# A change to a kernel

A Trainium2 kernel in raw Bass. Each change is traced through the code before it is run; then its result is given, and at the end why.

## The inputs

From the reference program:

~~~python
kernel_name = 'mk_gnn_ffn_d2_gnn_r32_1cc710'
~~~

The reference program's inputs, by name, type and shape:

~~~text
x: float32 [3125, 256]
src: int32 [50000]
dst: int32 [50000]
edge_weight: float32 [50000]
L0_gnn_weight: float32 [256, 256]
L0_gnn_bias: float32 [256]
L0_ffn_W_gat: float32 [256, 16]
L0_ffn_att_src: float32 [4, 4]
L0_ffn_att_dst: float32 [4, 4]
L0_ffn_b_gat: float32 [16]
L0_ffn_ln_gamma: float32 [16]
L0_ffn_ln_beta: float32 [16]
L0_ffn_W1: float32 [4, 256, 512]
L0_ffn_b1: float32 [4, 512]
L0_ffn_W2: float32 [4, 512, 256]
L0_ffn_b2: float32 [4, 256]
L0_ffn_edge_index: int32 [2, 32768]
L1_gnn_W1: float32 [256, 256]
L1_gnn_as1: float32 [4, 64]
L1_gnn_ad1: float32 [4, 64]
L1_gnn_b1: float32 [256]
L1_gnn_W2: float32 [256, 256]
L1_gnn_as2: float32 [4, 64]
L1_gnn_ad2: float32 [4, 64]
L1_gnn_b2: float32 [256]
L1_gnn_WN: float32 [256, 256]
L1_gnn_asN: float32 [4, 64]
L1_gnn_adN: float32 [4, 64]
L1_gnn_bN: float32 [256]
L1_ffn_Wr: float32 [256, 8]
L1_ffn_br: float32 [8]
L1_ffn_W1: float32 [8, 256, 512]
L1_ffn_b1: float32 [8, 512]
L1_ffn_W2: float32 [8, 512, 256]
L1_ffn_b2: float32 [8, 256]
L1_ffn_gamma: float32 [256]
L1_ffn_beta: float32 [256]
~~~

## The kernel

This version passes the check below. Parts that the changes do not touch are left out, as marked.

~~~python
from contextlib import ExitStack
import concourse.bass as bass
from concourse import mybir
P = 128
N = 3125
D = 256
E = 50000
EG = 32768
NT = (N + P - 1) // P
LAST = N - (NT - 1) * P
ET = 4
# ... lines 12 to 17 stand in the diff
LN_EPS = 1e-5
BIG = 1e30
ALU = mybir.AluOpType
ACT = mybir.ActivationFunctionType
AX = mybir.AxisListType
F32 = mybir.dt.float32
BF16 = mybir.dt.bfloat16
I32 = mybir.dt.int32
def chunks_for(edges):
    worst = (edges + NT * (CH - 1)) // CH
    return -(-worst // UNROLL) * UNROLL
NCH = chunks_for(E)
NCHG = chunks_for(EG)
class Chain:
    def __init__(self, eng, sem):
        self.eng, self.sem, self.n, self.base, self.i, self.per = eng, sem, 0, 0, None, 0
    def enter(self, i, per):
        self.i, self.per, self.base, self.n = i, per, self.base + self.n, 0
    def leave(self, trips):
        assert self.n == self.per, (self.n, self.per)
        self.i, self.base, self.n = None, self.base + self.per * trips, 0
    def next(self, ins):
        ins.then_inc(self.sem, 1)
        self.n += 1
        at = self.base + self.n
        self.eng.wait_ge(self.sem, at if self.i is None else self.i * self.per + at)
def setup(nc, block, m, x_in):
    made, loaded, zeroed, iotas = m.sem("const_made"), m.sem("x_loaded"), m.sem("x_zeroed"), m.sem("iota_made")
    steps = m.sem("setup_steps")
    @block.gpsimd
    def _(pool):
        nc.gpsimd.memset(m.ident[:, :], 0.0).then_inc(made, 1)
        nc.gpsimd.memset(m.before[:, :], 1.0).then_inc(made, 1)
        nc.gpsimd.iota(m.iota_i[:, :], pattern=[[1, P]], base=0, channel_multiplier=0).then_inc(iotas, 1)
        nc.gpsimd.iota(m.iota_c[:, :], pattern=[[1, NCH]], base=0, channel_multiplier=0).then_inc(iotas, 1)
        nc.gpsimd.iota(m.pid_i[:, :], pattern=[[1, 2]], base=0, channel_multiplier=1).then_inc(iotas, 1)
        pool.wait_ge(made, 2)
        nc.gpsimd.affine_select(out=m.ident[:, :], in_=m.ident[:, :], compare_op=ALU.not_equal, fill=1.0, base=0,
                                pattern=[[-1, P]], channel_multiplier=1).then_inc(made, 1)
        nc.gpsimd.affine_select(out=m.before[:, :], in_=m.before[:, :], compare_op=ALU.is_gt, fill=0.0, base=0,
                                pattern=[[1, P]], channel_multiplier=-1).then_inc(made, 1)
        pool.wait_ge(made, 4)
    @block.vector
    def _(dve):
        nc.vector.memset(m.x[:, NT - 1, :], 0.0).then_inc(zeroed, 1)
        nc.vector.memset(m.ones[:, :], 1.0)
        dve.wait_ge(iotas, 3)
        nc.vector.tensor_copy(m.iota[:, :], m.iota_i[:, :])
        nc.vector.tensor_copy(m.iotac[:, :], m.iota_c[:, :])
        nc.vector.tensor_copy(m.pid[:, :], m.pid_i[:, :]).then_inc(steps, 1)
        dve.wait_ge(steps, 1)
        nc.vector.tensor_scalar(m.dummy[:, 0:1], m.pid[:, 0:1], float(P * ET * NCH), None, ALU.add)
        nc.vector.tensor_scalar(m.dummy[:, 1:2], m.pid[:, 0:1], float(P * ET * NCHG), None, ALU.add)
        nc.vector.tensor_tensor(m.lower[:, :, :], m.iota[:, 0:8].unsqueeze(1).to_broadcast([P, 8, 8]),
                                m.iota[:, 0:8].unsqueeze(2).to_broadcast([P, 8, 8]), ALU.is_lt).then_inc(steps, 1)
        dve.wait_ge(steps, 2)
    @block.sync
    def _(sp):
        sp.dma_start(m.x[:, 0:NT - 1, :], x_in[0:(NT - 1) * P, :].rearrange("(t p) d -> p t d", p=P)).then_inc(loaded, 16)
        sp.wait_ge(zeroed, 1)
        sp.dma_start(m.x[0:LAST, NT - 1, :], x_in[(NT - 1) * P:N, :]).then_inc(loaded, 16)
        sp.wait_ge(loaded, 32)
def sort_edges(nc, block, m, name, key_in, val_in, w_in, nch, rec_dram, rec, bucket, trip_count):
    edges = key_in.shape[0]
    fc = 400 if edges == E else 256
    pf = edges // fc
    assert pf * fc == edges and fc % COPIES == 0
    ncol = nch * ET
    dummy = P * ncol
    half = COPIES // 2
    trips = fc // COPIES
    loaded, cleared, rec_filled, passed = (m.sem(f"{name}_{s}") for s in ("loaded", "cleared", "recfilled", "passed"))
    steps, ends, sums, placed, staged, back = (m.sem(f"{name}_{s}") for s in ("steps", "ends", "sums", "placed", "staged", "back"))
    sent = [m.dma_sem(f"{name}_sent{s}") for s in range(2)]
    key, hi, val = m.sort_key[:, 0:fc], m.sort_hi[:, 0:fc], m.sort_val[:, 0:fc]
    w, lo_f, val_f = m.sort_w[:, 0:fc], m.sort_lo_f[:, 0:fc], m.sort_val_f[:, 0:fc]
    lo_i, place, row = m.sort_lo[:, 0:fc], m.sort_place[:, 0:fc], m.sort_row[:, 0:fc]
    mask = m.work[:, 10000:15000].bitcast(BF16)[:, 0:NT * fc].rearrange("p (b f) -> p b f", b=NT)
    count = m.work[:, 0:NT * fc].rearrange("p (b f) -> p b f", b=NT)
# ... lines 97 to 101 left out
    parts = m.work[:, 0:COPIES * 3 * ncol].rearrange("p (k c) -> p k c", k=COPIES)
    @block.sync
    def _(sp):
# ... lines 105 to 109 left out
        for k in range(COPIES):
            sp.dma_start(rec_dram[k][0:dummy, :].rearrange("(p c) k -> p (c k)", p=P), m.work[:, 0:3 * ncol]).then_inc(rec_filled, 16)
# ... lines 112 to 116 left out
    def _(pe):
        pe.wait_ge(ends, 1)
        nc.tensor.matmul(ps_before, m.before[:, :], own, start=True, stop=True)
        nc.tensor.matmul(ps_total, m.ones[:, :], own, start=True, stop=True).then_inc(sums, 1)
    @block.vector
    def _(dve):
# ... lines 123 to 127 left out
        nc.vector.memset(m.work[:, 0:3 * ncol], 0.0).then_inc(cleared, 1)
# ... lines 129 to 136 left out
        flat = m.work[:, 10000:15000].bitcast(BF16)[:, 0:NT * fc]
        chain.next(nc.vector.tensor_tensor_scan(m.work[:, 0:NT * fc], m.ones[:, 0:1].to_broadcast([P, NT * fc]), flat,
# ... lines 139 to 148 left out
        chain.next(nc.vector.tensor_tensor_scan(cend, m.ones[:, 0:NT], nchunk, 0.0, ALU.mult, ALU.add))
# ... lines 150 to 162 left out
        cmp = m.work[:, 0:NT * nch].rearrange("p (c b) -> p c b", b=NT)
# ... lines 164 to 173 left out
        def stage(at, s):
            for q, column in enumerate((lo_f, val_f, w)):
                nc.vector.tensor_scalar(m.stage_rec[s][:, :, q], column[:, bass.ds(at, half)], 0.0, None, ALU.add)
            nc.vector.tensor_scalar(m.stage_row[s][:, :], row[:, bass.ds(at, half)], 0.0, None, ALU.add).then_inc(staged, 1)
        for s in range(2):
            stage(half * s, s)
        with dve.Fori(1, trips) as i:
            for s in range(2):
                dve.wait_ge(sent[s], i * (half * 16))
                stage(i * COPIES + half * s, s)
# ... lines 184 to 186 left out
        chain.next(nc.vector.tensor_copy(m.small[:, 0:1], m.ones[:, 0:1]))
# ... lines 188 to 203 left out
def norm_rows(nc, block, m, name, src, dst, tiles=NT):
    steps, var_ready, std_ready = m.sem(f"{name}_steps"), m.sem(f"{name}_var"), m.sem(f"{name}_std")
    square = m.work[:, 0:tiles * D].rearrange("p (t d) -> p t d", t=tiles)
# ... lines 207 to 225 left out
def project(nc, block, m, name, w_in, width, src, table, att_src=None, att_dst=None, keep_t=None):
# ... lines 227 to 249 left out
    def _(act):
        act.sem_inc(turned_sb, 1)
        with act.Fori(0, trips) as i:
            for j in range(GN):
                act.wait_ge(turned, i * GN + 1)
                nc.scalar.copy(xs[j][:, :], src[:, i * GN + j, :]).then_inc(staged, 1)
            for j in range(GN):
                act.wait_ge(turned, i * GN + j + 2)
                act.wait_ge(done, i * GN + 1)
                nc.scalar.copy(xt[j][:, :, :], ps_t[j]).then_inc(turned_sb, 1)
                if keep_t is not None:
                    nc.scalar.copy(keep_t[:, :, bass.ds(i * (GN * P) + j * P, P)], ps_t[j]).then_inc(turned_sb, 1)
    per = 2 if keep_t is not None else 1
    @block.tensor
    def _(pe):
        pe.sem_inc(turned, 1)
        pe.sem_inc(done, 1)
        with pe.Fori(0, trips) as i:
            for j in range(GN):
                pe.wait_ge(staged, i * GN + j + 1)
                pe.wait_ge(turned_sb, i * (GN * per) + (max(0, j - TB + 1) * per + 1))
                for k in range(2):
                    ins = nc.tensor.transpose(ps_t[j][:, k, :], xs[j][:, k * P:(k + 1) * P], m.ident[:, :])
                ins.then_inc(turned, 1)
            for j in range(GN):
# ... lines 275 to 277 left out
                for k in range(2):
                    ins = nc.tensor.matmul(ps_h[j], xt[j][:, k, :], wt[:, k, :], start=k == 0, stop=k == 1)
                ins.then_inc(done, 1)
    @block.vector
    def _(dve):
# ... lines 283 to 286 left out
        with dve.Fori(0, trips) as i:
            chain.enter(i, 0 if att_src is None else 2 * GN)
            for j in range(GN):
# ... lines 290 to 297 left out
                nc.vector.tensor_scalar(heads[:, :, dh], m.ones[:, 0:HEADS], 1.0, None, ALU.mult)
# ... lines 299 to 312 left out
def sum_edges(nc, block, m, name, table, rec, bucket, trip_count, nch):
# ... lines 314 to 317 left out
    nrec = ET * 3
    least, most = trip_bounds(nch)
    @block.vector
    def _(dve):
        def stage(c, s, first):
            nc.vector.tensor_scalar(m.stage[s][:, :, :].rearrange("p t k -> p (t k)"), rec[:, bass.ds(c * nrec, nrec)], 0.0, None, ALU.add).then_inc(copied, 1)
            dve.wait_ge(copied, c + 1)
            nc.vector.tensor_copy(m.stage_idx[s][:, :], m.stage[s][:, :, 1]).then_inc(staged, 1)
            for t in range(ET):
                ins = nc.vector.tensor_scalar(m.hot[s][:, t, :], m.iota[:, :], m.stage[s][:, t, 0:1], m.stage[s][:, t, 2:3],
                                              ALU.is_equal, ALU.mult)
            ins.then_inc(hot, 1)
        def take(c, s):
            b = dve.value_load(bucket[0:1, bass.ds(c, 1)], min_val=0, max_val=NT)
            dve.wait_ge(summed, c + 1)
            dve.wait_ge(taken, c + 1)
            nc.vector.tensor_tensor(m.acc[:, b, 0:D], m.acc[:, b, 0:D], ps[s], ALU.add).then_inc(taken, 1)
        dve.sem_inc(taken, 1)
        nc.vector.memset(m.acc[:, :, :], 0.0).then_inc(out, 1)
        dve.wait_ge(out, 1)
        for s in range(2):
            stage(s, s, True)
        pairs = dve.value_load(trip_count, min_val=least, max_val=most) * (UNROLL // 2)
        with dve.Fori(0, pairs + (UNROLL - 1)) as i:
            for s in range(2):
                take(i * 2 + s, s)
                stage(i * 2 + (2 + s), s, False)
        for s in range(2):
            take(pairs * 2 + (2 * UNROLL - 2 + s), s)
    @block.gpsimd
    def _(pool):
        pairs = pool.value_load(trip_count, min_val=least, max_val=most) * (UNROLL // 2)
        with pool.Fori(0, pairs + UNROLL) as i:
            for s in range(2):
                pool.wait_ge(staged, i * 2 + s + 1)
                pool.sem_inc(passed, 1)
                for t in range(ET):
                    nc.gpsimd.indirect_dma_start(
                        out=rows[s][:, t, :], out_offset=None, in_=table,
                        in_offset=bass.IndirectOffsetOnAxis(ap=m.stage_idx[s][:, t:t + 1], axis=0)).then_inc(landed[s], 16)
    @block.tensor
    def _(pe):
        pairs = pe.value_load(trip_count, min_val=least, max_val=most) * (UNROLL // 2)
        with pe.Fori(0, pairs + UNROLL) as i:
            for s in range(2):
                pe.wait_ge(hot, i * 2 + s + 1)
                pe.wait_ge(landed[s], i * (16 * ET) + 16 * ET)
                for t in range(ET):
                    ins = nc.tensor.matmul(ps[s], m.hot[s][:, t, :], rows[s][:, t, :], start=t == 0, stop=t == ET - 1)
                ins.then_inc(summed, 1)
def attend_edges(nc, block, m, name, width, table, rec, bucket, trip_count, nch):
    dh = width // HEADS
    w1 = dh + 1
    hw = HEADS * w1
    rw = hw + HEADS
    nrec = ET * 3
    SL = 4
    s_ = lambda n: m.sem(f"{name}_{n}")
    passed, copied, staged, hot, pen_r, offered, halved, hott, hott_sb, best, best_t, top, spread, score, wexp, shrink, scaled, summed, taken, chain_s = (
        s_(n) for n in ("passed", "copied", "staged", "hot", "pen", "offered", "halved", "hott", "hottsb", "best", "bestt", "top", "spread", "score", "wexp",
                        "shrink", "scaled", "summed", "taken", "chain"))
    landed = [m.dma_sem(f"{name}_landed{s}") for s in range(SL)]
    rows = [m.rows[s][:, :, 0:rw] for s in range(SL)]
    ps_hott, ps_best, ps_spread = m.psum[0], m.psum[1], m.psum[2]
    ps_sum = [m.psum[3 + s][:, 0:hw] for s in range(2)]
    least, most = trip_bounds(nch)
    U = UNROLL
    @block.gpsimd
    def _(pool):
        trips = pool.value_load(trip_count, min_val=least, max_val=most)
        with pool.Fori(0, trips + 2) as i:
            for s in range(SL):
                pool.wait_ge(staged, i * SL + s + 1)
                pool.sem_inc(passed, 1)
                for t in range(ET):
                    nc.gpsimd.indirect_dma_start(
                        out=rows[s][:, t, :], out_offset=None, in_=table,
                        in_offset=bass.IndirectOffsetOnAxis(ap=m.stage_idx[s][:, t:t + 1], axis=0)).then_inc(landed[s], 16)
# ... lines 396 to 422 stand in the diff
            chain.next(nc.vector.tensor_scalar(m.acc[:, b, hw:hw + 2 * HEADS], adm[:, 0:8], 0.0, None, ALU.add))
        def scores(c, s, z):
            sc = m.score[z]
            dve.wait_ge(spread, c + 1)
            sp = ps_spread[:, 0:8 * ET].rearrange("p (t k) -> p t k", t=ET)
            v = sc[:, :].rearrange("p (t h) -> p t h", t=ET)
            chain.next(nc.vector.tensor_tensor(v, rows[s][:, :, hw:rw], sp[:, :, 4:8], ALU.add))
            chain.next(nc.vector.scalar_tensor_tensor(sc[:, :], sc[:, :], 0.2, sc[:, :], ALU.mult, ALU.max))
            chain.next(nc.vector.tensor_tensor(v, v, sp[:, :, 0:4], ALU.subtract))
            nc.vector.tensor_scalar(sc[:, :], sc[:, :], 0.0, None, ALU.min).then_inc(score, 1)
        def scale(c, s, z):
            dve.wait_ge(wexp, c + 1)
            nc.vector.tensor_tensor(
                m.msg[z][:, 0:ET * hw].rearrange("p (t h w) -> p t h w", t=ET, h=HEADS),
                rows[s][:, :, 0:hw].rearrange("p t (h w) -> p t h w", h=HEADS),
                m.wexp[z][:, :].rearrange("p (t h) -> p t h", t=ET).unsqueeze(3).to_broadcast([P, ET, HEADS, w1]),
                ALU.mult).then_inc(scaled, 1)
        def take(b, c, z):
            acc = m.acc[:, b, 0:hw]
            dve.wait_ge(shrink, c + 1)
            chain.next(nc.vector.tensor_tensor(acc.rearrange("p (h w) -> p h w", h=HEADS), acc.rearrange("p (h w) -> p h w", h=HEADS),
                                               m.fac[z][:, :].unsqueeze(2).to_broadcast([P, HEADS, w1]), ALU.mult))
            dve.wait_ge(summed, c + 1)
            nc.vector.tensor_tensor(acc, acc, ps_sum[z], ALU.add).then_inc(taken, 1)
            dve.wait_ge(taken, c + 1)
        def body(c, k, first=False, left=U):
# ... lines 449 to 468 stand in the diff
        with dve.Fori(0, trips) as i:
            chain.enter(i, U * per)
            for k in range(U):
                body(i * U + (U + k), k)
        chain.leave(trips)
# ... lines 474 to 496 stand in the diff
            z, s2, i2 = k % 2, (k + 2) % SL, i + (k + 2) // SL
# ... lines 498 to 512 stand in the diff
            for k in range(U):
                back(i * U + (U + k), k, i + 1)
        for k in range(U):
            back(trips * U + (U + k), k, trips + 1, left=U - 1 - k)
    @block.tensor
    def _(pe):
        def turn_hot(c, s):
            pe.wait_ge(hot, c + 1)
            pe.wait_ge(hott_sb, c)
            for t in range(ET):
                ins = nc.tensor.transpose(ps_hott[:, t * P:(t + 1) * P], m.hot[s][:, t, :], m.ident[:, :])
            ins.then_inc(hott, 1)
        def turn_best(c):
            pe.wait_ge(best, c + 1)
            pe.wait_ge(top, c)
# ... lines 528 to 538 stand in the diff
            if not isinstance(c, int) or c >= 2:
                pe.wait_ge(taken, c + (-1))
            for t in range(ET):
                ins = nc.tensor.matmul(ps_sum[z], m.hot[s][:, t, :], m.msg[z][:, t * hw:(t + 1) * hw], start=t == 0, stop=t == ET - 1)
# ... lines 543 to 553 stand in the diff
        turn_hot(1, 1)
        turn_best(0)
        for k in range(U):
            body(k, k)
        with pe.Fori(0, trips) as i:
            for k in range(U):
                body(i * U + (U + k), k)
        for k in range(U):
            body(trips * U + (U + k), k, left=U - 1 - k)
def add_sums(nc, block, m, name, bias_in):
    loaded, steps = m.sem(f"{name}_loaded"), m.sem(f"{name}_steps")
    @block.sync
    def _(sp):
        sp.dma_start(m.bias[:, :], bias_in.partition_broadcast(P)).then_inc(loaded, 16)
    @block.vector
    def _(dve):
        chain = Chain(dve, steps)
        chain.next(nc.vector.tensor_tensor(m.x[:, :, :], m.x[:, :, :], m.acc[:, 0:NT, 0:D], ALU.add))
        dve.wait_ge(loaded, 16)
        chain.next(nc.vector.tensor_tensor(m.x[:, :, :], m.x[:, :, :], m.bias[:, :].unsqueeze(1).to_broadcast([P, NT, D]), ALU.add))
def attended(nc, m, chain, width, out):
    dh = width // HEADS
    acc = m.acc[:, 0:NT, 0:width + HEADS].rearrange("p t (h w) -> p t h w", h=HEADS)
    den = m.den[:, :, :]
    chain.next(nc.vector.tensor_scalar(den, acc[:, :, :, dh], 1e-16, None, ALU.add))
    chain.next(nc.vector.reciprocal(den, den))
    chain.next(nc.vector.tensor_tensor(out.rearrange("p t (h c) -> p t h c", h=HEADS), acc[:, :, :, 0:dh],
                                       den.unsqueeze(3).to_broadcast([P, NT, HEADS, dh]), ALU.mult))
def finish_layer(nc, block, m, name, layer, bias_in):
    loaded, steps = m.sem(f"{name}_loaded"), m.sem(f"{name}_steps")
    xt = m.hidden
    @block.sync
    def _(sp):
        sp.dma_start(m.bias[:, :], bias_in.partition_broadcast(P)).then_inc(loaded, 16)
    @block.vector
    def _(dve):
        chain = Chain(dve, steps)
        attended(nc, m, chain, D, xt)
        dve.wait_ge(loaded, 16)
        chain.next(nc.vector.tensor_tensor(xt, xt, m.bias[:, :].unsqueeze(1).to_broadcast([P, NT, D]), ALU.add))
        if layer == 0:
            chain.next(nc.vector.scalar_tensor_tensor(xt, xt, 0.0, m.xn[:, :, :], ALU.max, ALU.add))
        elif layer == 1:
            chain.next(nc.vector.tensor_scalar(xt, xt, 0.0, None, ALU.max))
        else:
            chain.next(nc.vector.tensor_tensor(xt, xt, m.xn[:, :, :], ALU.add))
            chain.next(nc.vector.scalar_tensor_tensor(m.x[:, :, :], xt, 0.0, m.x[:, :, :], ALU.max, ALU.add))
def gate_nodes(nc, block, m, name, b_in, gamma_in, beta_in):
    NE = 4
    loaded, steps, var_ready, std_ready, to_exp, exped = (m.sem(f"{name}_{s}") for s in ("loaded", "steps", "var", "std", "toexp", "exped"))
    W = 16
    at = [0]
    def take(*shape):
        n = 1
        for d in shape:
            n *= d
        v = m.work[:, at[0]:at[0] + n]
        at[0] += n
        return v
    agg = take(NT * W).rearrange("p (t c) -> p t c", t=NT)
    sq = take(NT * W).rearrange("p (t c) -> p t c", t=NT)
    mean, var, std, top, tot = (take(NT) for _ in range(5))
    sc = take(NT * NE).rearrange("p (t e) -> p t e", t=NT)
    rank = take(NT * NE).rearrange("p (t e) -> p t e", t=NT)
    gt = take(NT * NE * NE).rearrange("p (t i j) -> p t i j", t=NT, i=NE)
    eq = take(NT * NE * NE).rearrange("p (t i j) -> p t i j", t=NT, i=NE)
    def wide(a, w=W):
        return a.unsqueeze(2).to_broadcast([P, NT, w])
    def par(k):
        return m.bias[:, k * W:(k + 1) * W].unsqueeze(1).to_broadcast([P, NT, W])
    @block.sync
    def _(sp):
        for k, a in enumerate((b_in, gamma_in, beta_in)):
            sp.dma_start(m.bias[:, k * W:(k + 1) * W], a.partition_broadcast(P)).then_inc(loaded, 16)
    @block.vector
    def _(dve):
# ... lines 630 to 669 left out
def turn_rows(nc, block, m, name):
# ... lines 671 to 673 left out
    def _(act):
        act.sem_inc(out, 1)
        with act.Fori(0, NT // GN) as i:
            for j in range(GN):
                act.wait_ge(turned, i * GN + 1)
                nc.scalar.copy(m.slot_x[j][:, :], m.xn[:, i * GN + j, :]).then_inc(staged, 1)
            for j in range(GN):
                act.wait_ge(turned, i * GN + j + 2)
                nc.scalar.copy(m.xt[:, :, bass.ds(i * (GN * P) + j * P, P)], ps_t[j]).then_inc(out, 1)
    @block.tensor
    def _(pe):
        pe.sem_inc(turned, 1)
        with pe.Fori(0, NT // GN) as i:
            for j in range(GN):
                pe.wait_ge(staged, i * GN + j + 1)
                pe.wait_ge(out, i * GN + 1)
                for k in range(2):
                    ins = nc.tensor.transpose(ps_t[j][:, k, :], m.slot_x[j][:, k * P:(k + 1) * P], m.ident[:, :])
                ins.then_inc(turned, 1)
def route(nc, block, m, name, wr_in, br_in, w1_in, b1_in, w2_in, b2_in):
    NE = 8
    capacity = float(-(-int(N * 1.25) // NE))
    assert capacity == 489.0
# ... lines 697 to 700 left out
    work = m.work
    colsum = work[:, 12000:12000 + D]
    mu = work[:, 12256:12258]
    muw = work[:, 12300:12300 + 2 * P].rearrange("p (k n) -> p k n", k=2)
    wr = work[:, 12600:12600 + 2 * NE].rearrange("p (k e) -> p k e", k=2)
    br = work[:, 12620:12620 + NE]
    rw, ex, scl = work[:, 12640:12648], work[:, 12650:12658], work[:, 12660:12668]
    top, tot = work[:, 12670:12671], work[:, 12671:12672]
    gt = work[:, 12700:12764].rearrange("p (t i j) -> p t i j", t=1, i=NE)
    eq = work[:, 12764:12828].rearrange("p (t i j) -> p t i j", t=1, i=NE)
    rank = work[:, 12830:12838]
    sel, val, num = work[:, 12840:12848], work[:, 12850:12852], work[:, 12852:12854]
    diff = work[:, 12854:12855]
    ps_mean, ps_logit = m.psum[6][:, 0:2], m.psum[7][:, 0:NE]
    offs = work[:, 12860:12874]
# ... lines 716 to 721 left out
    def _(pe):
        pe.wait_ge(summed, 1)
        for k in range(2):
            nc.tensor.matmul(ps_mean[:, k:k + 1], colsum[:, k * P:(k + 1) * P], m.ones[:, 0:1], start=True, stop=False)
            ins = nc.tensor.matmul(ps_mean[:, k:k + 1], m.xn[0:LAST, NT - 1, k * P:(k + 1) * P], m.ones[0:LAST, 0:1], start=False, stop=True)
        ins.then_inc(mean_in, 1)
        pe.wait_ge(wide_in, 1)
        pe.wait_ge(loaded, 32)
        for k in range(2):
            ins = nc.tensor.matmul(ps_logit, muw[:, k, :], wr[:, k, :], start=k == 0, stop=k == 1)
        ins.then_inc(logits_in, 1)
# ... lines 733 to 796 left out
def experts(nc, block, m, name, ne, out, params=None):
# ... lines 798 to 804 left out
    ht = m.work[:, 0:KF * GN * P].rearrange("p (k n) -> p k n", k=KF)
# ... lines 806 to 818 left out
    @block.tensor
    def _(pe):
        pe.sem_inc(made, 1)
        for e in range(ne):
            s = e % 2
            if params is not None:
                pe.wait_ge(loaded[s], 64 * (e // 2 + 1))
            w1, w2, b2 = m.w1[s], m.w2[s], m.b2[s]
            with pe.Fori(0, trips) as i:
                for f in range(KF):
                    pe.wait_ge(gelud, i * KF + (e * trips * KF + f + 1))
                    for k in range(2):
                        for hf in range(2):
                            ins = nc.tensor.matmul(ps_h[f % 2][:, hf, :], w1[:, k, f * P:(f + 1) * P],
                                                   m.xt[:, k, bass.ds(i * (GN * P) + hf * half, half)], start=k == 0, stop=k == 1)
                    ins.then_inc(hidden, 1)
                pe.wait_ge(gelud, i * KF + (e * trips * KF + KF + 2))
                pe.wait_ge(added, i * GN + (e * NT + 1))
                for j in range(GN):
                    if j >= 4:
                        pe.wait_ge(added, i * GN + (e * NT + j - 2))
                    for k in range(KF):
                        nc.tensor.matmul(ps_y[j], ht[:, k, j * P:(j + 1) * P], w2[:, k, :], start=k == 0, stop=False)
                    nc.tensor.matmul(ps_y[j], m.ones[0:1, :], b2[0:1, :], start=False, stop=True).then_inc(made, 1)
    @block.scalar
    def _(act):
        act.sem_inc(gelud, 2)
        for e in range(ne):
            if params is not None:
                act.wait_ge(loaded[e % 2], 64 * (e // 2 + 1))
            with act.Fori(0, trips) as i:
                for f in range(KF):
                    act.wait_ge(hidden, i * KF + (e * trips * KF + f + 1))
                    act.wait_ge(made, i * GN + (e * NT + 1))
                    nc.scalar.activation(ht[:, f, :].rearrange("p (a n) -> p a n", a=2), ps_h[f % 2], ACT.Gelu,
                                         bias=m.b1[e % 2][:, f:f + 1]).then_inc(gelud, 1)
    @block.vector
    def _(dve):
        dve.sem_inc(added, 1)
        for e in range(ne):
            with dve.Fori(0, trips) as i:
                for j in range(GN):
                    t = i * GN + j
                    dve.wait_ge(made, i * GN + (e * NT + j + 2))
                    if e:
                        dve.wait_ge(added, i * GN + (e * NT + j - NT + 2))
                    nc.vector.scalar_tensor_tensor(out[:, t, :], ps_y[j], m.gates[:, e, bass.ds(t, 1)], out[:, t, :],
                                                   ALU.mult, ALU.add).then_inc(added, 1)
def finish(nc, block, m, gamma_in, beta_in, y_out):
    loaded, steps, made, stored = m.sem("fin_loaded"), m.sem("fin_steps"), m.sem("fin_made"), m.sem("fin_stored")
    @block.sync
    def _(sp):
        sp.dma_start(m.bias[:, :], gamma_in.partition_broadcast(P)).then_inc(loaded, 16)
        sp.dma_start(m.prod[:, 0, :], beta_in.partition_broadcast(P)).then_inc(loaded, 16)
        sp.wait_ge(made, 1)
        sp.dma_start(y_out[0:(NT - 1) * P, :].rearrange("(t p) d -> p t d", p=P), m.xn[:, 0:NT - 1, :]).then_inc(stored, 16)
        sp.dma_start(y_out[(NT - 1) * P:N, :], m.xn[0:LAST, NT - 1, :]).then_inc(stored, 16)
        sp.wait_ge(stored, 32)
    @block.vector
    def _(dve):
        chain = Chain(dve, steps)
        dve.wait_ge(loaded, 32)
        chain.next(nc.vector.tensor_tensor(m.x[:, :, :], m.x[:, :, :], m.prod[:, 0, :].unsqueeze(1).to_broadcast([P, NT, D]), ALU.add))
        chain.next(nc.vector.tensor_tensor(m.xn[:, :, :], m.xn[:, :, :], m.bias[:, :].unsqueeze(1).to_broadcast([P, NT, D]), ALU.mult))
        nc.vector.tensor_tensor(m.xn[:, :, :], m.xn[:, :, :], m.x[:, :, :], ALU.add).then_inc(made, 1)
class Memory:
    turn = 0
    semaphores = None
def memory(nc, ctx):
    m = Memory()
    def sb(name, shape, dt=F32):
        return ctx.enter_context(nc.sbuf_tensor(name, shape, dt))
    m.dma_sem = lambda name: ctx.enter_context(nc.semaphore(name))
    m.x = sb("x", [P, NT, D])
    m.xn = sb("xn", [P, NT, D])
    m.xt = sb("xt", [P, 2, NT * P])
# ... lines 895 to 901 stand in the diff
    cols = [flat[:, 400 * k:400 * (k + 1)] for k in range(10)]
    m.sort_key, m.sort_val, m.sort_lo, m.sort_place, m.sort_row = (c.bitcast(I32) for c in cols[0:5])
    m.sort_hi, m.sort_w, m.sort_hi2, m.sort_lo_f, m.sort_val_f = cols[5:10]
    m.sort_small = flat[:, 4000:4000 + 8 * 32].rearrange("p (k n) -> p k n", k=8)
    m.sort_small_i = flat[:, 4300:4300 + NT].bitcast(I32)
    m.trips = sb("trips", [P, 3], I32)
    m.stage_rec = [sb(f"stage_rec{s}", [P, COPIES // 2, 3]) for s in range(2)]
    m.stage_row = [sb(f"stage_row{s}", [P, COPIES // 2], I32) for s in range(2)]
    m.ident, m.before, m.ones, m.iota = (sb(n, [P, P]) for n in ("ident", "before", "ones", "iota"))
    m.iota_i = m.work[:, 0:P].bitcast(I32)
    m.iota_c = m.work[:, P:P + NCH].bitcast(I32)
    m.pid_i = m.work[:, 300:302].bitcast(I32)
    m.iotac, m.pid, m.dummy, m.lower = sb("iotac", [P, NCH]), sb("pid", [P, 2]), sb("dummy_rows", [P, 2]), sb("lower", [P, 8, 8])
    m.stats = sb("stats", [P, 3, NT])
    m.bias, m.prod, m.att = sb("bias", [P, D]), sb("prod", [P, 2, D]), sb("att", [P, 2, D])
    m.small, m.idle = sb("small", [P, 16]), sb("idle", [P, 1])
    m.gates = sb("gates", [P, 4, NT])
    m.expert_rows = sb("expert_rows", [P, 14], I32)
    m.slot_x = [m.work[:, 256 * j:256 * (j + 1)] for j in range(GN)]
    m.slot_xt = [m.work[:, 1280 + 256 * j:1280 + 256 * (j + 1)].rearrange("p (k n) -> p k n", k=2) for j in range(GN)]
    m.w_mat = m.work[:, 2560:3072].rearrange("p (k n) -> p k n", k=2)
    at = [0]
    def view(*shape):
        n = 1
        for d in shape:
            n *= d
        v = m.work[:, at[0]:at[0] + n]
        at[0] += n
        if len(shape) == 2:
            v = v.rearrange("p (a b) -> p a b", a=shape[0])
        return v
    RW = D + 2 * HEADS
# ... lines 934 to 941 stand in the diff
    m.stage_idx = [view(ET).bitcast(I32) for _ in range(4)]
    m.adm = [view(3 * HEADS) for _ in range(2)]
    m.old = view(3 * HEADS)
    m.drop = [view(HEADS) for _ in range(2)]
# ... lines 946 to 952 stand in the diff
    m.b1 = [view(4) for _ in range(2)]
    m.b2 = [view(D) for _ in range(2)]
    assert at[0] <= 12000
    m.psum_all = ctx.enter_context(nc.psum_tensor("psum", [P, 8, 512], F32))
    m.psum = [m.psum_all[:, k, :] for k in range(8)]
    return m
SEMAPHORES = 40
class Stage:
    def __init__(self, nc, m):
        self.nc, self.m = nc, m
        if m.semaphores is None:
            m.semaphores = max(nc.free_semaphores) + 1 - 2 * SEMAPHORES
    def __enter__(self):
        nc, m = self.nc, self.m
        self.ctx = ExitStack()
        mine, other = m.semaphores + m.turn * SEMAPHORES, m.semaphores + (1 - m.turn) * SEMAPHORES
        numbers = iter(range(mine, mine + SEMAPHORES))
        m.sem = lambda name: self.ctx.enter_context(nc.semaphore(name, num=next(numbers)))
        self.block = nc.Block()
        block = self.block.__enter__()
        @block.sync
        def _(sp):
            sp.sem_clear(range(other, other + SEMAPHORES))
        m.turn = 1 - m.turn
        return block
    def __exit__(self, *error):
        self.block.__exit__(*error)
        return self.ctx.__exit__(*error)
def program(nc, a, y_out):
    with ExitStack() as ctx:
        m = memory(nc, ctx)
        table_sum = nc.dram_tensor("table_sum", [NT * P, D], F32).ap()
        table_gate = nc.dram_tensor("table_gate", [NT * P, 24], F32).ap()
        table_att = nc.dram_tensor("table_att", [NT * P, D + 2 * HEADS], F32).ap()
        sorted_dram = [[nc.dram_tensor(f"sorted{k}_{c}", [P * ET * n + P, 3], F32).ap() for c in range(COPIES)]
                       for k, n in enumerate((NCH, NCHG, NCH))]
        xn, hidden = m.xn[:, :, :], m.hidden
        with Stage(nc, m) as block:
            setup(nc, block, m, a["x"])
        graphs = ((a["src"], a["dst"], a["edge_weight"], NCH),
                  (a["L0_ffn_edge_index"][1], a["L0_ffn_edge_index"][0], None, NCHG),
                  (a["dst"], a["src"], None, NCH))
        for k, (key, val, w, nch) in enumerate(graphs):
            with Stage(nc, m) as block:
                sort_edges(nc, block, m, f"sort{k}", key, val, w, nch, sorted_dram[k], m.rec[k][:, :], m.bucket[k][:, :], m.trips[:, k:k + 1])
        with Stage(nc, m) as block:
            norm_rows(nc, block, m, "norm0", m.x[:, :, :], xn)
        with Stage(nc, m) as block:
            project(nc, block, m, "sup", a["L0_gnn_weight"], D, m.xn, table_sum)
        with Stage(nc, m) as block:
            sum_edges(nc, block, m, "sum", table_sum, m.rec[0], m.bucket[0], m.trips[0:1, 0:1], NCH)
        with Stage(nc, m) as block:
            add_sums(nc, block, m, "addsum", a["L0_gnn_bias"])
            norm_rows(nc, block, m, "norm1", m.x[:, :, :], xn)
        with Stage(nc, m) as block:
            project(nc, block, m, "gate", a["L0_ffn_W_gat"], 16, m.xn, table_gate, a["L0_ffn_att_src"], a["L0_ffn_att_dst"], keep_t=m.xt)
        with Stage(nc, m) as block:
            attend_edges(nc, block, m, "gatt", 16, table_gate, m.rec[1], m.bucket[1], m.trips[0:1, 1:2], NCHG)
        with Stage(nc, m) as block:
            gate_nodes(nc, block, m, "gates", a["L0_ffn_b_gat"], a["L0_ffn_ln_gamma"], a["L0_ffn_ln_beta"])
        with Stage(nc, m) as block:
            experts(nc, block, m, "ffn0", 4, m.x, (a["L0_ffn_W1"], a["L0_ffn_b1"], a["L0_ffn_W2"], a["L0_ffn_b2"]))
        with Stage(nc, m) as block:
            norm_rows(nc, block, m, "norm2", m.x[:, :, :], xn)
        layers = (("W1", "as1", "ad1", "b1"), ("W2", "as2", "ad2", "b2"), ("WN", "asN", "adN", "bN"))
        for k, (w, att_src, att_dst, b) in enumerate(layers):
            with Stage(nc, m) as block:
                project(nc, block, m, f"l{k}p", a["L1_gnn_" + w], D, m.xn if k == 0 else hidden, table_att,
                        a["L1_gnn_" + att_src], a["L1_gnn_" + att_dst])
            with Stage(nc, m) as block:
                attend_edges(nc, block, m, f"l{k}e", D, table_att, m.rec[2], m.bucket[2], m.trips[0:1, 2:3], NCH)
            with Stage(nc, m) as block:
                finish_layer(nc, block, m, f"l{k}f", k, a["L1_gnn_" + b])
        with Stage(nc, m) as block:
            norm_rows(nc, block, m, "norm3", m.x[:, :, :], xn)
# ... lines 1028 to 1056 left out
~~~

## The check

Each version is built for the chip and then run in the instruction-level simulator with its race detector on. The run must end, and the outputs must be finite and agree with the reference within bounds. A version can fail by a data race, a semaphore race, a deadlock, NaN or inf, wrong values, a read of memory that it has not written, or a refusal by the build. The simulator fills memory that was never written with NaN and refuses most reads of bytes that still belong to an earlier tile.

## Change 1, to the kernel above

~~~diff
--- before.py
+++ after.py
@@ -12,6 +12,7 @@
 CH = ET * P
 F = 512
 UNROLL = 4
+WORK = 17200
 COPIES = 8
 GN = 5
 HEADS = 4
@@ -396,27 +397,34 @@
     @block.vector
     def _(dve):
         chain = Chain(dve, chain_s)
-        def stage(c, s):
+        def copy_records(c, s):
             nc.vector.tensor_scalar(m.stage[s][:, :, :].rearrange("p t k -> p (t k)"), rec[:, bass.ds(c * nrec, nrec)], 0.0, None, ALU.add).then_inc(copied, 1)
+        def copy_index(c, s):
             dve.wait_ge(copied, c + 1)
             nc.vector.tensor_copy(m.stage_idx[s][:, :], m.stage[s][:, :, 1]).then_inc(staged, 1)
+        def one_hot(c, s):
             nc.vector.tensor_tensor(m.hot[s][:, :, :], m.iota[:, :].unsqueeze(1).to_broadcast([P, ET, P]),
                                     m.stage[s][:, :, 0:1].to_broadcast([P, ET, P]), ALU.is_equal).then_inc(hot, 1)
-        def maximum(c):
+        def maximum(c, z):
             dve.wait_ge(offered, c + 1)
             dve.wait_ge(best_t, c)
-            nc.vector.tensor_tensor(m.offer[:, 0:2, :], m.offer[:, 0:2, :], m.offer[:, 2:4, :], ALU.max).then_inc(halved, 1)
+            offer = m.offer[z]
+            nc.vector.tensor_tensor(offer[:, 0:2, :], offer[:, 0:2, :], offer[:, 2:4, :], ALU.max).then_inc(halved, 1)
             dve.wait_ge(halved, c + 1)
-            nc.vector.tensor_tensor(m.best[:, :], m.offer[:, 0, :], m.offer[:, 1, :], ALU.max).then_inc(best, 1)
+            nc.vector.tensor_tensor(m.best[:, :], offer[:, 0, :], offer[:, 1, :], ALU.max).then_inc(best, 1)
         def load_bucket(c):
             return dve.value_load(bucket[0:1, bass.ds(c, 1)], min_val=0, max_val=NT)
-        def raise_top(b, c, z):
+        def raise_top(b, c, z, stage=None):
             adm, drop, sm, old = m.adm[z], m.drop[z], m.small, m.old
             nc.vector.tensor_scalar(old[:, :], m.acc[:, b, hw:hw + 3 * HEADS], 0.0, None, ALU.add)
             dve.wait_ge(best_t, c + 1)
             chain.next(nc.vector.tensor_reduce(sm[:, 0:4], ps_best[:, :].rearrange("p (h e) -> p h e", h=HEADS), AX.X, ALU.max))
+            if stage:
+                copy_records(*stage)
             chain.next(nc.vector.tensor_tensor(adm[:, 0:4], old[:, 0:4], sm[:, 0:4], ALU.max))
             nc.vector.tensor_copy(adm[:, 8:12], old[:, 8:12])
+            if stage:
+                copy_index(*stage)
             chain.next(nc.vector.tensor_tensor(sm[:, 4:8], adm[:, 0:4], old[:, 8:12], ALU.add))
             chain.next(nc.vector.scalar_tensor_tensor(adm[:, 4:8], sm[:, 4:8], 0.2, sm[:, 4:8], ALU.mult, ALU.max))
             nc.vector.tensor_tensor(drop[:, :], old[:, 4:8], adm[:, 4:8], ALU.subtract).then_inc(top, 1)
@@ -449,20 +457,23 @@
             s, z = k % SL, k % 2
             b = load_bucket(c)
             b_before = None if first else load_bucket(c + (-1))
-            raise_top(b, c, z)
-            if left >= 1:
-                maximum(c + 1)
-            scores(c, s, z)
+            ahead = (c + 3, (s + 3) % SL)
+            raise_top(b, c, z, ahead if left >= 3 else None)
             if not first:
                 take(b_before, c + (-1), 1 - z)
             if left >= 3:
-                stage(c + 3, (s + 3) % SL)
+                one_hot(*ahead)
+            scores(c, s, z)
+            if left >= 1:
+                maximum(c + 1, 1 - z)
             scale(c, s, z)
         chain.next(nc.vector.memset(m.acc[:, NT, :], 0.0))
         trips = dve.value_load(trip_count, min_val=least, max_val=most)
         for c in range(3):
-            stage(c, c)
-        maximum(0)
+            copy_records(c, c)
+            copy_index(c, c)
+            one_hot(c, c)
+        maximum(0, 0)
         for k in range(U):
             body(k, k, first=k == 0)
         per = 5 + 3 + 1
@@ -474,23 +485,24 @@
         for k in range(U):
             body(trips * U + (U + k), k, left=U - 1 - k)
         take(load_bucket(trips * U + (2 * U - 1)), trips * U + (2 * U - 1), (U - 1) % 2)
+        nc.vector.tensor_copy(m.old[:, 0:1], m.ones[:, 0:1])
     @block.scalar
     def _(act):
-        def front(c, s, z):
+        def front(c, s):
             act.wait_ge(hot, c + 1)
             if not isinstance(c, int) or c:
                 act.wait_ge(offered, c)
             nc.scalar.activation(m.pen[:, :, :], m.hot[s][:, :, :], ACT.Copy, bias=-BIG, scale=BIG).then_inc(pen_r, 1)
             act.wait_ge(hott, c + 1)
-            nc.scalar.copy(m.hott[z][:, :, :].rearrange("p t e -> p (t e)"), ps_hott[:, :]).then_inc(hott_sb, 1)
-        def offer(c, s, i):
+            nc.scalar.copy(m.hott[s][:, :, :].rearrange("p t e -> p (t e)"), ps_hott[:, :]).then_inc(hott_sb, 1)
+        def offer(c, s, i, z):
             act.wait_ge(landed[s], i * (16 * ET) + 16 * ET)
             act.wait_ge(pen_r, c + 1)
-            if not isinstance(c, int) or c:
-                act.wait_ge(best, c)
+            if not isinstance(c, int) or c >= 2:
+                act.wait_ge(best, c + (-1))
             for t in range(ET):
                 for h in range(HEADS):
-                    ins = nc.scalar.activation(m.offer[:, t, h * P:(h + 1) * P], m.pen[:, t, :], ACT.Identity,
+                    ins = nc.scalar.activation(m.offer[z][:, t, h * P:(h + 1) * P], m.pen[:, t, :], ACT.Identity,
                                                bias=rows[s][:, t, hw + h:hw + h + 1])
             ins.then_inc(offered, 1)
         def back(c, k, i, left=U):
@@ -498,15 +510,15 @@
             act.wait_ge(top, c + 1)
             nc.scalar.activation(m.fac[z][:, :], m.drop[z][:, :], ACT.Exp).then_inc(shrink, 1)
             if left >= 2:
-                front(c + 2, s2, z)
+                front(c + 2, s2)
             act.wait_ge(score, c + 1)
             nc.scalar.activation(m.wexp[z][:, :], m.score[z][:, :], ACT.Exp).then_inc(wexp, 1)
             if left >= 2:
-                offer(c + 2, s2, i2)
+                offer(c + 2, s2, i2, z)
         trips = act.value_load(trip_count, min_val=least, max_val=most)
         for c in range(2):
-            front(c, c, c)
-            offer(c, c, 0)
+            front(c, c)
+            offer(c, c, 0, c)
         for k in range(U):
             back(k, k, 0)
         with act.Fori(0, trips) as i:
@@ -528,11 +540,11 @@
             for h in range(HEADS):
                 ins = nc.tensor.transpose(ps_best[:, h * P:(h + 1) * P], m.best[:, h * P:(h + 1) * P], m.ident[:, :])
             ins.then_inc(best_t, 1)
-        def spread_top(c, z):
+        def spread_top(c, s, z):
             pe.wait_ge(top, c + 1)
             pe.wait_ge(hott_sb, c + 1)
             for t in range(ET):
-                ins = nc.tensor.matmul(ps_spread[:, 8 * t:8 * t + 8], m.hott[z][:, t, :], m.adm[z][:, 4:12], start=True, stop=True)
+                ins = nc.tensor.matmul(ps_spread[:, 8 * t:8 * t + 8], m.hott[s][:, t, :], m.adm[z][:, 4:12], start=True, stop=True)
             ins.then_inc(spread, 1)
         def sums(c, s, z):
             pe.wait_ge(scaled, c + 1)
@@ -543,11 +555,11 @@
             ins.then_inc(summed, 1)
         def body(c, k, left=U):
             s, z = k % SL, k % 2
-            spread_top(c, z)
+            if left >= 2:
+                turn_hot(c + 2, (s + 2) % SL)
+            spread_top(c, s, z)
             if left >= 1:
                 turn_best(c + 1)
-            if left >= 2:
-                turn_hot(c + 2, (s + 2) % SL)
             sums(c, s, z)
         trips = pe.value_load(trip_count, min_val=least, max_val=most)
         turn_hot(0, 0)
@@ -895,7 +907,7 @@
     m.hidden = m.xt[:, :, :].rearrange("p k n -> p (k n)").rearrange("p (t d) -> p t d", t=NT)
     m.acc = sb("acc", [P, NT + 1, D + 4 * HEADS])
     m.den = sb("den", [P, NT, HEADS])
-    m.work = sb("work", [P, 15000])
+    m.work = sb("work", [P, WORK])
     m.rec = [sb(f"rec{k}", [P, n * ET * 3]) for k, n in enumerate((NCH, NCHG, NCH))]
     m.bucket = [sb(f"bucket{k}", [P, n], I32) for k, n in enumerate((NCH, NCHG, NCH))]
     flat = m.xt[:, :, :].rearrange("p k n -> p (k n)")
@@ -934,8 +946,8 @@
     m.rows = [view(ET, RW) for _ in range(4)]
     m.hot = [view(ET, P) for _ in range(4)]
     m.pen = view(ET, P)
-    m.offer = view(ET, HEADS * P)
-    m.hott = [view(ET, P) for _ in range(2)]
+    m.offer = [view(ET, HEADS * P) for _ in range(2)]
+    m.hott = [view(ET, P) for _ in range(4)]
     m.best = view(HEADS * P)
     m.msg = [view(ET * (D + HEADS)) for _ in range(2)]
     m.stage = [view(ET, 3) for _ in range(4)]
@@ -946,7 +958,7 @@
     m.fac = [view(HEADS) for _ in range(2)]
     m.score = [view(ET * HEADS) for _ in range(2)]
     m.wexp = [view(ET * HEADS) for _ in range(2)]
-    assert at[0] <= 15000
+    assert at[0] <= WORK, at[0]
     at[0] = 4 * GN * P
     m.w1 = [view(2, F) for _ in range(2)]
     m.w2 = [view(4, D) for _ in range(2)]
~~~

### Trace

1. Hunks in order.
   - `WORK = 17200` is added.
   - DVE `stage` splits into `copy_records`, `copy_index` and `one_hot`. `maximum` takes `z` and uses `m.offer[z]`. `raise_top` runs the first two pieces inside itself.
   - DVE `body` becomes raise_top(c), take(c-1), one_hot(c+3), scores(c), maximum(c+1), scale(c). The prologue follows the split.
   - A trailing `tensor_copy` into `m.old` is added.
   - ACT: `hott[s]` replaces `hott[z]`, `offer` writes `m.offer[z]`, and its wait is `best >= c-1` for c >= 2.
   - PE: `turn_hot(c+2)` moves ahead of `spread_top(c)`, which reads `hott[s]`.
   - Memory: work has 17200 words, two offers and four hotts.

2. Views in work. rows 4·4·264 = 4224; hot to 6272; pen to 6784; offer 2·2048 to 10880; hott 4·512 to 12928; best to 13440; msg 2·1040 to 15520; stage to 15568; idx to 15584; adm to 15608; old to 15620; drop to 15628; fac to 15636; score to 15668; wexp to 15700. The assert against 17200 holds. Expert views restart at 2560 as before.

3. SBUF total in words, with NCH = 124 and NCHG = 88. x, xn and xt are 19200; acc 26·272 = 7072; den 100; work 17200; rec 4032; bucket 336; trips 3; stage_rec and stage_row 32; four [P,P] tensors 512; iotac, pid, dummy and lower 192; stats 75; bias, prod and att 1280; small and idle 17; gates 100; expert_rows 14. The sum is 50165 words, 200660 bytes. The Trainium skill page on SBUF gives about 208 KiB usable, 212992 bytes. It fits with about 12 KB over.

4. Words above 15000 are new memory that could hold NaN. Does anything read them unwritten? The end of msg is written by `scale` before `sums`; stage by `copy_records`; idx by `copy_index`; `old` by the first line of `raise_top`. adm is written as 0:4, 8:12 and 4:8 before `top`, and the PE reads 4:12. drop, fac, score and wexp each have a producer ahead of their semaphore. `sum_edges` also writes its stage slots before reading them. No unwritten read.

5. Chain count against `per = 5 + 3 + 1`. raise_top has the reduce, the adm max, the sm add, the 0.2 maximum and the acc write: 5. scores has 3 and take has 1. Total 9, and the split pieces use `copied`, `staged` and `hot`, not the chain.

6. DVE read-after-write inside `raise_top`. `old` is written, then the reduce is waited through `chain.next`, so the later reads of old and sm are covered. `copy_records(c+3)` is followed by the adm max, then `copy_index` waits `copied >= c+4`, which is exactly the increment of that copy (the first body: c = 0, the fourth increment, wait 4). `one_hot` comes later and is covered by that same wait. `adm[8:12]` is not read on DVE; the PE reads it after `top`, which follows two chained instructions.

7. `staged` now fires before take(c-1). Can the gather of chunk c+3 overwrite rows of chunk c-1, the same slot mod 4, too early? Readers of rows c-1 are ACT `offer(c-1)` and DVE scores and scale of c-1. DVE passed `offered >= c+1` in maximum(c) in the previous body. scale(c-1) precedes the waited reduce of raise_top(c) on a strict FIFO queue, and copy_index comes after that wait. Pool starts only at `staged >= c+4`. Take c = 1: rows[0] is refilled for chunk 4 after scale(0) and after offered reached 2. Safe.

8. `stage_idx[(c+3)%4]` was read by the four gathers of chunk c-1. ACT waited for the full 64 on `landed[s]` before offer(c-1), and DVE saw `offered`. The same path puts the old landed wait before the new increments on that semaphore, so no count is shared between trips.

9. `hot[(c+3)%4]` held chunk c-1. PE `sums(c-1)` reads it, and one_hot comes after take(c-1), which waits `summed >= c`. In the first body take is absent, and one_hot(3) fills slot 3 for the first time. The ACT pen read of hot c-1 precedes offer(c-1). Holds.

10. Double offer. offer(c+2) writes `offer[z]`, last read by maximum(c), and waits `best >= c+1`, which is maximum(c)'s increment. Chunks 0 and 1 use separate, fresh slots. `body` calls `maximum(c+1, 1-z)`, and four chunks per trip keep parity. `pen` is still guarded by `offered >= c` in `front`.

11. hott has four slots because PE now transposes c+2 before spread_top(c). ACT writes slot (c+2)%4, last read by spread_top(c-2). DVE waited on that spread in scores(c-2), before `top` of c, and ACT waits `top >= c+1`. In bank 0, `turn_hot(c+2)` waits `hott_sb >= c+2`, so ACT's read of c+1 is over.

12. Other buffers under the new order.
   - Bank 2: spread_top(c) waits top(c), issued after scores(c-1), whose reads are chained.
   - Bank 1: turn_best(c+1) waits `top >= c+1`, after reduce(c).
   - best: maximum(c+1) waits `best_t >= c+1`.
   - fac[1-z]: take(c-1) reads it before top(c+1), which ACT needs to overwrite it.
   - drop[z]: rewritten in body c, after take(c-2) saw `shrink` in body c-1.
   - adm[z]: rewritten after spread(c-2) was seen.
   - msg[z]: scale(c) comes after take(c-2) saw `summed`.
   - ps_sum[z]: sums(c) waits `taken >= c-1`, take(c-2)'s increment.

13. Deadlock, steady body c. raise_top needs turn_best(c), in PE body c-1 behind turn_hot(c+1) and spread_top(c-1). turn_hot(c+1) needs hot c+2 (DVE body c-2) and front(c) (ACT back c-2). take(c-1) needs sums(c-1), whose `scaled` and `taken` are already past. scores(c) needs spread(c), behind turn_hot(c+2): hot c+3 from body c-1, and hott_sb c+2 from front(c+1) in ACT back(c-1), which needs top(c-1) and turn_hot(c+1). maximum(c+1) needs offer(c+1), which follows score(c-1) and needs best >= c. scale(c) needs ACT back(c): front(c+2) needs turn_hot(c+2), already ahead of spread. No cycle.

14. The ends. At c = 0, maximum(1) needs offered 2: ACT's prologue does front and offer for 0 and 1, with PE turn_hot(0) and turn_hot(1), the latter needing hott_sb 1. Offer(1) has no best wait. In the tail, k = 0 gives left 3 and stages the last chunk; k = 1 has left 2, and PE and ACT prepare the last; k = 3 does no maximum. Pool covers (trips+2)·4 chunks, matching.

15. Data meaning. take(c-1) still follows raise_top(c), which touches acc columns hw onward, while take uses 0:hw. Successive takes stay in order with `taken` waited. The results are the same.

16. The last `tensor_copy` into `m.old` has no increment. Does a next stage collide? old sits at 15608. norm uses up to 6400, experts stay under 12000, and route's printed fixed views end at 12874. `m.ones` is only read. Closed for these stages.

17. Forecast. The riskiest new access is the earlier gather into `rows` permitted by the early `staged`. It is closed by `dve.wait_ge(offered, c + 1)` together with the waited reduce after `scale`. No fault was found in space, counts, slots or waits. The remaining doubt lies in how the race detector follows these transitive orders. The version should pass.

Verdict before the run: it passes the check (chance of passing: 92 in 100).

### Result

The version passed the check.

## Why change 1 passed

A near version failed with a data race:

~~~text
RaceCondition: Single-core race (core 0)
WRITE(work) without proper synchronization with prior op READ(work) which is PE instruction #671, but this WRITE is only synchronized with PE instructions through #670.
Prior Instruction I-3805 :  PE Matmult wait:S[gatt_hottsb]>=1 out=[dt.float32@psum_set+1024:[[4096, 128], [1, 8]]] in=[dt.float32@work_set+14564:[[16000, 128], [1, 8]], dt.float32@work_set+10880:[[16000, 128], [1, 128]]] start_tensor_calc=True stop_tensor_calc=True tile_size=(128, 128) tile_position=(0, 0) 
[cut]
~~~

From that version to this one (the hunks that bear on the fault; 4 others are left out):

~~~diff
--- before.py
+++ after.py
@@ -495,5 +495,5 @@
             nc.scalar.activation(m.pen[:, :, :], m.hot[s][:, :, :], ACT.Copy, bias=-BIG, scale=BIG).then_inc(pen_r, 1)
             act.wait_ge(hott, c + 1)
-            nc.scalar.copy(m.hott[z][:, :, :].rearrange("p t e -> p (t e)"), ps_hott[:, :]).then_inc(hott_sb, 1)
+            nc.scalar.copy(m.hott[s][:, :, :].rearrange("p t e -> p (t e)"), ps_hott[:, :]).then_inc(hott_sb, 1)
         def offer(c, s, i, z):
             act.wait_ge(landed[s], i * (16 * ET) + 16 * ET)
@@ -541,9 +541,9 @@
                 ins = nc.tensor.transpose(ps_best[:, h * P:(h + 1) * P], m.best[:, h * P:(h + 1) * P], m.ident[:, :])
             ins.then_inc(best_t, 1)
-        def spread_top(c, z):
+        def spread_top(c, s, z):
             pe.wait_ge(top, c + 1)
             pe.wait_ge(hott_sb, c + 1)
             for t in range(ET):
-                ins = nc.tensor.matmul(ps_spread[:, 8 * t:8 * t + 8], m.hott[z][:, t, :], m.adm[z][:, 4:12], start=True, stop=True)
+                ins = nc.tensor.matmul(ps_spread[:, 8 * t:8 * t + 8], m.hott[s][:, t, :], m.adm[z][:, 4:12], start=True, stop=True)
             ins.then_inc(spread, 1)
         def sums(c, s, z):
@@ -558,5 +558,5 @@
             if left >= 2:
                 turn_hot(c + 2, (s + 2) % SL)
-            spread_top(c, z)
+            spread_top(c, s, z)
             if left >= 1:
                 turn_best(c + 1)
@@ -948,5 +948,5 @@
     m.pen = view(ET, P)
     m.offer = [view(ET, HEADS * P) for _ in range(2)]
-    m.hott = [view(ET, P) for _ in range(2)]
+    m.hott = [view(ET, P) for _ in range(4)]
     m.best = view(HEADS * P)
     m.msg = [view(ET * (D + HEADS)) for _ in range(2)]
~~~

The riskiest place is the transposed one-hot buffer, because PE now issues `turn_hot(c + 2, ...)` before `spread_top(c, s, z)`. ACT's copy of chunk c+2 waits for `top >= c + 1` and `hott >= c + 3`. In the old order, that `hott` value also showed that the matmuls of `spread_top(c)` had finished. In the new order it shows only that PE work through the transposes ahead of them has.

The near version kept two slots. Its message names PE #671, a matmul waiting `gatt_hottsb >= 1` and reading work at 10880, which is `hott[0]`, and at 14564, which is `adm[0][:, 4:12]`. That is the first matmul of `spread_top(0)`. The writer is cut from the message; it is likely ACT's `front(2)` copy into `hott[0]`, ordered only through #670, the last transpose of `turn_hot(2)`.

`m.hott = [view(ET, P) for _ in range(4)]`, indexed by `s`, moves that write to slot 2. The previous reader of slot (c+2)%4 is `spread_top(c-2)`. DVE waits for it with `dve.wait_ge(spread, c + 1)` in `scores(c-2)`, before the `top` increment of chunk c that ACT awaits. The deciding rule comes from the code and the message: a semaphore wait covers only PE work up to the increment it sees.

On a chip. No chip run of this version is shown, and a pass in the simulator leaves that open.

The trace in hindsight. The forecast was right. Step 11 decided it: four slots put the ACT write behind `spread_top(c-2)`, and `scores(c-2)` followed by `top` orders them. The recounted figures hold: the views end at 15700, the SBUF total is 50165 words or 200660 bytes, and the chain count is 9. Step 17 ranked the early gather into `rows` as the riskiest access, while the near run failed at `hott`; the ordering given for `rows` in step 7 is nevertheless correct. The pass settles its doubt about how the race detector follows the transitive orders. Step 16 covers later users of `work` only as far as they are printed.

To carry over. When a producer on an in-order engine is moved ahead of a reader of the same rotating buffer, list every wait on that producer's semaphore that also stood for the reader's completion, and check that the slot count or another wait now covers it.
